# Embedding lookups, pairwise feature products and a three-layer scoring network

A Trainium2 kernel in raw Bass, and a series of changes to it. Each change is traced through the code, then its result is given.

The kernel scores 512 samples in four tiles of 128. Eight small tables are looked up on the PE as one-hot matmuls against a high and a low part of the table, and the other 18 are gathered by Pool DMAs, transposed on the PE in units of up to four and copied by ACT into `feat`. Gram matmuls on `feat` give all feature products, ACT and DVE drain them into `blocks`, DVE transposes them and picks the pairs, and three matmul layers follow. The list returned by `plan` fixes the stage order that PE, ACT and DVE each walk, and hand-placed semaphores order the engines against each other. `feat_ps` banks rotate by `turn` with `feat_copied`, and `gram_ps` serves first the hot sums and then the gram units.

## The inputs

The reference program's inputs, by name, type and shape:

~~~text
r_dense_features: float32 [512, 128]
ids: int32 [512, 26]
tbl_0: float32 [1000, 128]
tbl_1: float32 [1000, 128]
tbl_2: float32 [12500, 128]
tbl_3: float32 [12500, 128]
tbl_4: float32 [12500, 128]
tbl_5: float32 [1000, 128]
tbl_6: float32 [1000, 128]
tbl_7: float32 [12500, 128]
tbl_8: float32 [125000, 128]
tbl_9: float32 [1000, 128]
tbl_10: float32 [1000, 128]
tbl_11: float32 [12500, 128]
tbl_12: float32 [1250, 128]
tbl_13: float32 [1250, 128]
tbl_14: float32 [12500, 128]
tbl_15: float32 [12500, 128]
tbl_16: float32 [12500, 128]
tbl_17: float32 [1000, 128]
tbl_18: float32 [1000, 128]
tbl_19: float32 [12500, 128]
tbl_20: float32 [1250, 128]
tbl_21: float32 [1250, 128]
tbl_22: float32 [1000, 128]
tbl_23: float32 [1000, 128]
tbl_24: float32 [1000, 128]
tbl_25: float32 [1000, 128]
W_top1: float32 [607, 512]
b_top1: float32 [512]
W_top2: float32 [512, 256]
b_top2: float32 [256]
W_top3: float32 [256, 1]
~~~

## The kernel

This version passes the check below.

~~~python
from contextlib import ExitStack
import numpy as np
import concourse.bass as bass
from concourse import mybir
F32 = mybir.dt.float32
F32R = mybir.dt.float32r
I32 = mybir.dt.int32
ALU = mybir.AluOpType
ACT = mybir.ActivationFunctionType
P = 128
B, D = 512, 128
TABLES = 26
F = TABLES + 1
TILES = B // P
N1, N2 = 512, 256
C1, C2 = N1 // P, N2 // P
K_PAIR = (F - 1) // 2
F_CHUNK = 9
PAIR_CHUNKS = F // F_CHUNK
PAIR_ROWS = F_CHUNK * K_PAIR
PAIRS = F * (F - 1) // 2
FEATURE_PAD = 32
SQUARE_STRIDE = F + K_PAIR
SAMPLES = 4
GROUP = SAMPLES * F
GROUPS_IN_BANK = 512 // GROUP
UNIT_BANKS = 2
UNIT_GROUPS = GROUPS_IN_BANK * UNIT_BANKS
TILE_GROUPS = P // SAMPLES
GRAM_UNITS = TILE_GROUPS // UNIT_GROUPS
SMALL_ROWS, SMALL_CHUNKS = 1000, 8
SMALL_PARTS = SMALL_ROWS // SMALL_CHUNKS
HOT = 8
SLOTS = 3
DVE_CHUNKS = SMALL_CHUNKS - 1
DVE_ONEHOTS = 8
ACT_ONEHOTS = 2
WARM_UP = 10
ROWS_UNIT = 4
def plan(units):
    rows = [[("rows", t, q) for q in range(units)] for t in range(TILES)]
    order = []
    early = [("dense", 0, 0)] + rows[0] + rows[1]
    for k in range(HOT):
        order += [("hot", k, 0), early.pop(0)]
    order += early
    def gram(t, first, count):
        return [("gram", t, unit) for unit in range(first, first + count)]
    half = (units + 1) // 2
    order += gram(0, 0, 4) + [("square", 0, 0)] + rows[2][:half - 1]
    order += gram(1, 0, 2) + [("pairs", 0, 0)] + gram(1, 2, 1) + [("layer1", 0, 0)] + gram(1, 3, 1)
    order += [("square", 1, 0)] + rows[2][half - 1:] + [("layer2", 0, 0)]
    order += gram(2, 0, 1) + [("layer3", 0, 0)] + gram(2, 1, 1) + [("pairs", 1, 0)] + gram(2, 2, 1)
    order += [("layer1", 1, 0)] + gram(2, 3, 1) + [("square", 2, 0)] + rows[3][:1]
    order += [("layer2", 1, 0)] + rows[3][1:2] + [("layer3", 1, 0), ("pairs", 2, 0)] + rows[3][2:half]
    order += rows[3][half:] + gram(3, 0, 4) + [("square", 3, 0), ("layer1", 2, 0)]
    order += [("pairs", 3, 0), ("layer2", 2, 0), ("layer3", 2, 0)]
    order += [("layer1", 3, 0), ("layer2", 3, 0), ("layer3", 3, 0)]
    return order
def placed_features(hot, gathered):
    return [0] + [1 + i for i in gathered] + [1 + i for i in hot]
def split_tables(rows_of):
    hot = [i for i in range(TABLES) if rows_of[i] == SMALL_ROWS][:HOT]
    return hot, [i for i in range(TABLES) if i not in hot]
def build_tower(nc, dense, ids, ids_t, tables, w1, b1, w2, b2, w3, out):
    hot, gathered = split_tables([a.shape[0] for a in tables])
    units = [gathered[i:i + ROWS_UNIT] for i in range(0, len(gathered), ROWS_UNIT)]
    order = plan(len(units))
    turn = {}
    for stage in order:
        if stage[0] in ("dense", "rows", "pairs"):
            turn[stage] = len(turn)
    with ExitStack() as ctx:
        def sbuf(name, shape, dtype=F32):
            return ctx.enter_context(nc.sbuf_tensor(name, shape, dtype))
        def psum(name, cols=512):
            return ctx.enter_context(nc.psum_tensor(name, [P, cols], F32))
        def sem(name):
            return ctx.enter_context(nc.semaphore(name))
        index = sbuf("index", [P, TILES, TABLES], I32)
        ident = sbuf("ident", [P, P])
        row_of = sbuf("row_of", [P, SMALL_CHUNKS])
        minus_row = sbuf("minus_row", [P, 1])
        distance = sbuf("distance", [P, B])
        dense_sb = sbuf("dense_sb", [P, TILES, D])
        rows = sbuf("rows", [P, TILES, len(gathered), D])
        feat = sbuf("feat", [P, TILES, TILE_GROUPS, SAMPLES, FEATURE_PAD])
        dense_t = sbuf("dense_t", [P, B])
        table_raw = sbuf("table_raw", [P, SLOTS, SMALL_CHUNKS * D])
        ids_row = sbuf("ids_row", [P, SLOTS, B], I32)
        table_high = sbuf("table_high", [P, 2, SMALL_CHUNKS * D], F32R)
        table_low = sbuf("table_low", [P, 2, SMALL_CHUNKS * D], F32R)
        onehot = sbuf("onehot", [P, DVE_ONEHOTS + ACT_ONEHOTS, B], F32R)
        blocks = sbuf("blocks", [P, 2, F, 32])
        square = sbuf("square", [P, SQUARE_STRIDE * (F + 1)])
        pairs = sbuf("pairs", [P, 2, PAIRS])
        pairs_t = sbuf("pairs_t", [P, 2, PAIR_CHUNKS, P])
        hidden1 = sbuf("hidden1", [P, 2, C1, P])
        hidden2 = sbuf("hidden2", [P, 2, C2, P])
        w1_dense = sbuf("w1_dense", [P, 3, N1])
        w1_pairs = sbuf("w1_pairs", [P, PAIR_CHUNKS, N1])
        w2_sb = sbuf("w2_sb", [P, C1, N2])
        b1_sb = sbuf("b1_sb", [P, C1])
        b2_sb = sbuf("b2_sb", [P, C2])
        w3_sb = sbuf("w3_sb", [P, C2])
        y_sb = sbuf("y_sb", [1, B])
        feat_ps = [psum(f"feat_ps{i}") for i in range(2)]
        gram_ps = [psum(f"gram_ps{i}", 512 * UNIT_BANKS) for i in range(2)]
        act_ps = psum("act_ps")
        dve_ps = psum("dve_ps")
        y_col = (C1 // 2 + 1) * P
        ids_in = sem("ids_in")
        dense_in = sem("dense_in")
        table_in = [sem(f"table_in{i}") for i in range(SLOTS)]
        ids_row_in = [sem(f"ids_row_in{i}") for i in range(SLOTS)]
        weights_in = sem("weights_in")
        rows_in = [[sem(f"rows_in{t}_{q}") for q in range(len(units))] for t in range(TILES)]
        ident_zero = sem("ident_zero")
        ident_ready = sem("ident_ready")
        row_of_ready = sem("row_of_ready")
        minus_row_ready = sem("minus_row_ready")
        pad_ready = sem("pad_ready")
        w1_sum_ready = sem("w1_sum_ready")
        high_ready = sem("high_ready")
        low_ready = sem("low_ready")
        onehot_by_dve = sem("onehot_by_dve")
        distance_ready = sem("distance_ready")
        onehot_by_act = sem("onehot_by_act")
        onehot_used = sem("onehot_used")
        feat_ready = sem("feat_ready")
        feat_copied = sem("feat_copied")
        hot_copied = sem("hot_copied")
        gram_ready = sem("gram_ready")
        gram_by_act = sem("gram_by_act")
        gram_by_dve = sem("gram_by_dve")
        square_turned = sem("square_turned")
        square_ready = sem("square_ready")
        pairs_taken = sem("pairs_taken")
        layer1_ready = sem("layer1_ready")
        relu1_by_act = sem("relu1_by_act")
        relu1_by_dve = sem("relu1_by_dve")
        layer2_ready = sem("layer2_ready")
        relu2_by_act = sem("relu2_by_act")
        relu2_by_dve = sem("relu2_by_dve")
        layer3_ready = sem("layer3_ready")
        y_copied = sem("y_copied")
        y_out = sem("y_out")
        block = ctx.enter_context(nc.Block())
        def onehot_of(k, c):
            if c < DVE_CHUNKS:
                slot = (DVE_CHUNKS * k + c) % DVE_ONEHOTS
            else:
                slot = DVE_ONEHOTS + k % ACT_ONEHOTS
            return onehot[0:SMALL_PARTS, slot, :]
        def high_of(k):
            return table_high[0:SMALL_PARTS, k % 2, :]
        def low_of(k):
            return table_low[0:SMALL_PARTS, k % 2, :]
        def hidden1_ps(c):
            half = C1 // 2
            return (act_ps, dve_ps)[c // half][:, P * (c % half):P * (c % half + 1)]
        def hidden2_ps(c):
            return (act_ps, dve_ps)[c][:, C1 // 2 * P:(C1 // 2 + 1) * P]
        def feature_slot(f):
            return feat[:, :, :, :, f].rearrange("p t s j -> p t j s")
        def samples_of(bank):
            return bank[:, 0:B].rearrange("p (t j s) -> p t j s", t=TILES, j=SAMPLES)
        def gram_block(v, j):
            banks = gram_ps[v % 2][32 * j:32 * j + 32, :].rearrange("p (n c) -> p n c", n=UNIT_BANKS)
            own = banks[:, :, 0:GROUPS_IN_BANK * GROUP].rearrange("p n (i s g) -> p g n i s", s=SAMPLES, g=F)
            return own[:, :, :, :, j]
        def block_slot(t, q, j):
            dst = blocks[32 * j:32 * j + 32, t % 2, :, UNIT_GROUPS * q:UNIT_GROUPS * (q + 1)]
            return dst.rearrange("p g (n i) -> p g n i", n=UNIT_BANKS)
        @block.sync
        def _(sp):
            sp.dma_start(index[:, :, :], ids.rearrange("(t p) f -> p t f", p=P)).then_inc(ids_in, 16)
            for k, i in enumerate(hot):
                if k >= SLOTS:
                    sp.wait_ge(low_ready, k - SLOTS + 1)
                    sp.wait_ge(onehot_by_dve, DVE_CHUNKS * (k - SLOTS + 1))
                    sp.wait_ge(onehot_by_act, k - SLOTS + 1)
                sp.dma_start(ids_row[0:SMALL_PARTS, k % SLOTS, :],
                             ids_t[i:i + 1, :].broadcast_to((SMALL_PARTS, B))).then_inc(ids_row_in[k % SLOTS], 16)
                sp.dma_start(table_raw[0:SMALL_PARTS, k % SLOTS, :],
                             tables[i].rearrange("(p c) d -> p (c d)", c=SMALL_CHUNKS)).then_inc(table_in[k % SLOTS], 16)
                if k == 0:
                    sp.dma_start(dense_sb[:, :, :], dense.rearrange("(t p) d -> p t d", p=P)).then_inc(dense_in, 16)
            sp.dma_start(w1_dense[:, 0:2, :], w1[0:2 * D, :].rearrange("(c p) n -> p c n", p=P)).then_inc(weights_in, 16)
            sp.dma_start(w1_pairs[0:PAIR_ROWS, :, :],
                         w1[2 * D:2 * D + PAIRS, :].rearrange("(c p) n -> p c n", p=PAIR_ROWS)).then_inc(weights_in, 16)
            sp.dma_start(w2_sb[:, :, :], w2.rearrange("(c p) n -> p c n", p=P)).then_inc(weights_in, 16)
            sp.dma_start(b1_sb[:, :], b1).then_inc(weights_in, 16)
            sp.dma_start(b2_sb[:, :], b2).then_inc(weights_in, 16)
            sp.dma_start(w3_sb[:, :], w3).then_inc(weights_in, 16)
            sp.wait_ge(y_copied, TILES)
            sp.dma_start(out.rearrange("b o -> o b"), y_sb[:, :]).then_inc(y_out, 16)
            sp.wait_ge(y_out, 16)
        @block.gpsimd
        def _(pool):
            pool.iota(row_of[:, :], pattern=[[1, SMALL_CHUNKS]], base=0, channel_multiplier=SMALL_CHUNKS,
                      allow_small_or_imprecise_dtypes=True).then_inc(row_of_ready, 1)
            pool.iota(minus_row[:, :], pattern=[[1, 1]], base=-DVE_CHUNKS, channel_multiplier=-SMALL_CHUNKS,
                      allow_small_or_imprecise_dtypes=True).then_inc(minus_row_ready, 1)
            pool.memset(ident[:, :], 0.0).then_inc(ident_zero, 1)
            pool.wait_ge(ident_zero, 1)
            pool.affine_select(out=ident[:, :], in_=ident[:, :], compare_op=ALU.not_equal, fill=1.0, base=0,
                               pattern=[[-1, P]], channel_multiplier=1).then_inc(ident_ready, 1)
            pool.wait_ge(ids_in, 16)
            for t in range(TILES):
                for q, unit in enumerate(units):
                    for i in unit:
                        pool.indirect_dma_start(
                            out=rows[:, t, gathered.index(i), :], out_offset=None, in_=tables[i],
                            in_offset=bass.IndirectOffsetOnAxis(ap=index[:, t, i:i + 1], axis=0),
                        ).then_inc(rows_in[t][q], 16)
        @block.tensor
        def _(pe):
            def take_feat_bank(u):
                if u >= 2:
                    pe.wait_ge(feat_copied, u - 1)
                return feat_ps[u % 2]
            pe.wait_ge(ident_ready, 1)
            for _ in range(WARM_UP):
                pe.matmul(feat_ps[0][:, 0:P], ident[:, :], ident[:, :], start=True, stop=True)
            for stage in order:
                name, i, q = stage
                t = i
                if name == "dense":
                    pe.wait_ge(dense_in, 16)
                    bank = take_feat_bank(turn[stage])
                    for tile in range(TILES):
                        last = pe.transpose(bank[:, P * tile:P * (tile + 1)], dense_sb[:, tile, :], ident[:, :])
                    last.then_inc(feat_ready, 1)
                elif name == "hot":
                    bank = gram_ps[i % 2][:, 0:B]
                    if i >= 2:
                        pe.wait_ge(hot_copied, i - 1)
                    pe.wait_ge(high_ready, i + 1)
                    def wait_onehot(c):
                        if c < DVE_CHUNKS:
                            pe.wait_ge(onehot_by_dve, DVE_CHUNKS * i + c + 1)
                        else:
                            pe.wait_ge(onehot_by_act, i + 1)
                    def product(part, c):
                        return pe.matmul(bank, part[:, D * c:D * (c + 1)], onehot_of(i, c),
                                         start=(c == 0 and part is high), stop=(c == SMALL_CHUNKS - 1 and part is low))
                    high, low = high_of(i), low_of(i)
                    if i == 0:
                        for c in range(SMALL_CHUNKS):
                            wait_onehot(c)
                            product(high, c)
                        pe.wait_ge(low_ready, 1)
                        for c in range(SMALL_CHUNKS):
                            product(low, c).then_inc(onehot_used, 1)
                    else:
                        pe.wait_ge(low_ready, i + 1)
                        for c in range(SMALL_CHUNKS):
                            wait_onehot(c)
                            product(high, c)
                            product(low, c).then_inc(onehot_used, 1)
                elif name == "rows":
                    bank = take_feat_bank(turn[stage])
                    pe.wait_ge(rows_in[t][q], 16 * len(units[q]))
                    for n, table in enumerate(units[q]):
                        last = pe.transpose(bank[:, P * n:P * (n + 1)], rows[:, t, gathered.index(table), :], ident[:, :])
                    last.then_inc(feat_ready, 1)
                elif name == "gram":
                    if q == 0:
                        pe.wait_ge(feat_copied, 1 + turn["dense", 0, 0])
                        pe.wait_ge(hot_copied, HOT)
                        pe.wait_ge(feat_copied, 1 + max(turn[s] for s in turn if s[:2] == ("rows", t)))
                        pe.wait_ge(pad_ready, 1)
                    v = GRAM_UNITS * t + q
                    if v >= 2:
                        pe.wait_ge(gram_by_act, 2 * (v - 1))
                        pe.wait_ge(gram_by_dve, 2 * (v - 1))
                    for n in range(UNIT_GROUPS):
                        own = feat[:, t, UNIT_GROUPS * q + n, :, :]
                        at = 512 * (n // GROUPS_IN_BANK) + GROUP * (n % GROUPS_IN_BANK)
                        last = pe.matmul(gram_ps[v % 2][:, at:at + GROUP], own.rearrange("p j f -> p (j f)"),
                                         own[:, :, 0:F], start=True, stop=True)
                    last.then_inc(gram_ready, 1)
                elif name == "pairs":
                    bank = take_feat_bank(turn[stage])
                    pe.wait_ge(pairs_taken, t + 1)
                    for c in range(PAIR_CHUNKS):
                        last = pe.transpose(bank[0:PAIR_ROWS, P * c:P * (c + 1)],
                                            pairs[:, t % 2, PAIR_ROWS * c:PAIR_ROWS * (c + 1)], ident[:, :])
                    last.then_inc(feat_ready, 1)
                elif name == "layer1":
                    pe.wait_ge(weights_in, 6 * 16)
                    pe.wait_ge(w1_sum_ready, 1)
                    pe.wait_ge(feat_copied, turn["pairs", t, 0] + 1)
                    for c in range(C1):
                        if t >= 1 and c == 0:
                            pe.wait_ge(relu2_by_act, t)
                        if t >= 1 and c == C1 // 2:
                            pe.wait_ge(y_copied, t)
                        own = hidden1_ps(c)
                        cols = slice(P * c, P * (c + 1))
                        pe.matmul(own, w1_dense[:, 2, cols], dense_t[:, P * t:P * (t + 1)], start=True, stop=False)
                        for m in range(PAIR_CHUNKS):
                            last = pe.matmul(own, w1_pairs[0:PAIR_ROWS, m, cols], pairs_t[0:PAIR_ROWS, t % 2, m, :],
                                             start=False, stop=(m == PAIR_CHUNKS - 1))
                        last.then_inc(layer1_ready, 1)
                elif name == "layer2":
                    for c in range(C2):
                        for m in range(C1):
                            if c == 0 and m == 0:
                                pe.wait_ge(relu1_by_act, C1 // 2 * (t + 1))
                            if c == 0 and m == C1 // 2:
                                pe.wait_ge(relu1_by_dve, C1 // 2 * (t + 1))
                            last = pe.matmul(hidden2_ps(c), w2_sb[:, m, P * c:P * (c + 1)],
                                             hidden1[:, t % 2, m, :], start=(m == 0), stop=(m == C1 - 1))
                        last.then_inc(layer2_ready, 1)
                elif name == "layer3":
                    for m in range(C2):
                        if m == 0:
                            pe.wait_ge(relu2_by_act, t + 1)
                            pe.wait_ge(relu2_by_dve, t + 1)
                        last = pe.matmul(dve_ps[0:1, y_col:y_col + P], w3_sb[:, m:m + 1], hidden2[:, t % 2, m, :],
                                         start=(m == 0), stop=(m == C2 - 1))
                    last.then_inc(layer3_ready, 1)
        @block.scalar
        def _(act):
            def round_high(k):
                act.wait_ge(table_in[k % SLOTS], 16 * (k // SLOTS + 1))
                if k >= 2:
                    act.wait_ge(onehot_used, SMALL_CHUNKS * (k - 1))
                act.activation(high_of(k), table_raw[0:SMALL_PARTS, k % SLOTS, :], ACT.Copy).then_inc(high_ready, 1)
            def last_onehot(k):
                if k == 0:
                    act.wait_ge(minus_row_ready, 1)
                if k >= 1:
                    act.wait_ge(onehot_by_act, k)
                act.wait_ge(ids_row_in[k % SLOTS], 16 * (k // SLOTS + 1))
                act.activation(distance[0:SMALL_PARTS, :], ids_row[0:SMALL_PARTS, k % SLOTS, :], ACT.Abs,
                               bias=minus_row[0:SMALL_PARTS, :]).then_inc(distance_ready, 1)
                act.wait_ge(distance_ready, k + 1)
                if k >= ACT_ONEHOTS:
                    act.wait_ge(onehot_used, SMALL_CHUNKS * (k - ACT_ONEHOTS + 1))
                act.activation(onehot_of(k, DVE_CHUNKS), distance[0:SMALL_PARTS, :], ACT.Relu,
                               bias=1.0, scale=-1.0).then_inc(onehot_by_act, 1)
            round_high(0)
            last_onehot(0)
            for stage in order:
                name, i, q = stage
                t = i
                if name == "hot":
                    if i + 1 < HOT:
                        round_high(i + 1)
                        last_onehot(i + 1)
                    act.wait_ge(onehot_used, SMALL_CHUNKS * (i + 1))
                    act.activation(feature_slot(1 + len(gathered) + i), samples_of(gram_ps[i % 2]),
                                   ACT.Copy).then_inc(hot_copied, 1)
                elif name in ("dense", "rows", "pairs"):
                    u = turn[stage]
                    bank = feat_ps[u % 2]
                    act.wait_ge(feat_ready, u + 1)
                    if name == "dense":
                        act.activation(dense_t[:, :], bank[:, :], ACT.Copy)
                        act.activation(feature_slot(0), samples_of(bank), ACT.Copy).then_inc(feat_copied, 1)
                    elif name == "pairs":
                        if t >= 2:
                            act.wait_ge(layer1_ready, C1 * (t - 1))
                        act.activation(pairs_t[0:PAIR_ROWS, t % 2, :, :],
                                       bank[0:PAIR_ROWS, 0:PAIR_CHUNKS * P].rearrange("p (c b) -> p c b", b=P),
                                       ACT.Copy).then_inc(feat_copied, 1)
                    else:
                        first, count = 1 + ROWS_UNIT * q, len(units[q])
                        src = bank[:, 0:P * count].rearrange("p (f j s) -> p j s f", f=count, j=SAMPLES)
                        dst = feat[:, t, :, :, first:first + count].rearrange("p s j f -> p j s f")
                        act.activation(dst, src, ACT.Copy).then_inc(feat_copied, 1)
                elif name == "gram":
                    if t >= 2 and q == 0:
                        act.wait_ge(square_turned, t - 1)
                    v = GRAM_UNITS * t + q
                    act.wait_ge(gram_ready, v + 1)
                    for j in (2, 3):
                        act.activation(block_slot(t, q, j), gram_block(v, j), ACT.Copy).then_inc(gram_by_act, 1)
                elif name == "layer1":
                    act.wait_ge(weights_in, 6 * 16)
                    if t >= 2:
                        act.wait_ge(layer2_ready, C2 * (t - 1))
                    act.wait_ge(layer1_ready, C1 * t + C1 // 2)
                    for c in range(C1 // 2):
                        act.activation(hidden1[:, t % 2, c, :], hidden1_ps(c), ACT.Relu,
                                       bias=b1_sb[:, c:c + 1]).then_inc(relu1_by_act, 1)
                elif name == "layer2":
                    if t >= 2:
                        act.wait_ge(layer3_ready, t - 1)
                    act.wait_ge(layer2_ready, C2 * t + 1)
                    act.activation(hidden2[:, t % 2, 0, :], hidden2_ps(0), ACT.Relu,
                                   bias=b2_sb[:, 0:1]).then_inc(relu2_by_act, 1)
        @block.vector
        def _(dve):
            dve.memset(feat[:, :, :, :, F:FEATURE_PAD].rearrange("p t s j f -> p (t s j) f"), 0.0).then_inc(pad_ready, 1)
            for stage in order:
                name, i, q = stage
                t = i
                if name == "hot":
                    def subtract_high():
                        dve.wait_ge(table_in[i % SLOTS], 16 * (i // SLOTS + 1))
                        dve.wait_ge(high_ready, i + 1)
                        if i >= 2:
                            dve.wait_ge(onehot_used, SMALL_CHUNKS * (i - 1))
                        dve.tensor_tensor(low_of(i), table_raw[0:SMALL_PARTS, i % SLOTS, :], high_of(i).bitcast(F32),
                                          ALU.subtract).then_inc(low_ready, 1)
                    if i == 0:
                        dve.wait_ge(row_of_ready, 1)
                    else:
                        subtract_high()
                    dve.wait_ge(ids_row_in[i % SLOTS], 16 * (i // SLOTS + 1))
                    for c in range(DVE_CHUNKS):
                        old = DVE_CHUNKS * i + c - DVE_ONEHOTS
                        if old >= 0:
                            dve.wait_ge(onehot_used, SMALL_CHUNKS * (old // DVE_CHUNKS) + old % DVE_CHUNKS + 1)
                        dve.tensor_scalar(onehot_of(i, c), ids_row[0:SMALL_PARTS, i % SLOTS, :],
                                          row_of[0:SMALL_PARTS, c:c + 1], None, ALU.is_equal).then_inc(onehot_by_dve, 1)
                    if i == 0:
                        subtract_high()
                elif name == "gram":
                    v = GRAM_UNITS * t + q
                    dve.wait_ge(gram_ready, v + 1)
                    for j in (0, 1):
                        dve.tensor_copy(block_slot(t, q, j), gram_block(v, j)).then_inc(gram_by_dve, 1)
                elif name == "square":
                    dve.wait_ge(gram_by_act, 2 * GRAM_UNITS * (t + 1))
                    dve.wait_ge(gram_by_dve, 2 * GRAM_UNITS * (t + 1))
                    if t >= 1:
                        dve.wait_ge(pairs_taken, t)
                    own = square[:, 0:F * SQUARE_STRIDE].rearrange("p (g f) -> p g f", g=F)
                    dve.transpose(own[:, :, 0:FEATURE_PAD], blocks[:, t % 2, :, :]).then_inc(square_turned, 1)
                    dve.wait_ge(square_turned, t + 1)
                    dve.tensor_copy(own[:, F - K_PAIR:F, F:F + K_PAIR], own[:, F - K_PAIR:F, 0:K_PAIR])\
                       .then_inc(square_ready, 1)
                    dve.wait_ge(square_ready, t + 1)
                    if t >= 2:
                        dve.wait_ge(feat_copied, turn["pairs", t - 2, 0] + 1)
                    diagonals = square[:, 1:1 + F * (SQUARE_STRIDE + 1)].rearrange("p (f x) -> p f x", f=F)
                    dve.tensor_copy(pairs[:, t % 2, :].rearrange("p (f k) -> p f k", f=F), diagonals[:, :, 0:K_PAIR])\
                       .then_inc(pairs_taken, 1)
                    if t == 0:
                        dve.wait_ge(weights_in, 6 * 16)
                        dve.tensor_tensor(w1_dense[:, 2, :], w1_dense[:, 0, :], w1_dense[:, 1, :], ALU.add)\
                           .then_inc(w1_sum_ready, 1)
                elif name == "layer1":
                    if t >= 2:
                        dve.wait_ge(layer2_ready, C2 * (t - 1))
                    dve.wait_ge(layer1_ready, C1 * (t + 1))
                    for c in range(C1 // 2, C1):
                        dve.tensor_scalar(hidden1[:, t % 2, c, :], hidden1_ps(c), b1_sb[:, c:c + 1],
                                          0.0, ALU.add, ALU.max).then_inc(relu1_by_dve, 1)
                elif name == "layer2":
                    if t >= 2:
                        dve.wait_ge(layer3_ready, t - 1)
                    dve.wait_ge(layer2_ready, C2 * t + 2)
                    dve.tensor_scalar(hidden2[:, t % 2, 1, :], hidden2_ps(1), b2_sb[:, 1:2], 0.0, ALU.add,
                                      ALU.max).then_inc(relu2_by_dve, 1)
                elif name == "layer3":
                    dve.wait_ge(layer3_ready, t + 1)
                    dve.tensor_copy(y_sb[:, P * t:P * (t + 1)], dve_ps[0:1, y_col:y_col + P]).then_inc(y_copied, 1)
def w1_row_order(feature_at):
    upper = {}
    for f in range(F):
        for g in range(f + 1, F):
            upper[f, g] = D + len(upper)
    order = list(range(D)) + list(range(D + PAIRS, 2 * D + PAIRS))
    for f in range(F):
        for k in range(1, K_PAIR + 1):
            a, b = feature_at[f], feature_at[(f + k) % F]
            order.append(upper[min(a, b), max(a, b)])
    return np.array(order)
def kernel(**inputs):
    import concourse.bacc as bacc
    from concourse.bass_utils import run_bass_kernel_spmd
    nc = bacc.Bacc("TRN2", target_bir_lowering=False, num_devices=1)
    arrays = {}
    def given(name, a):
        a = np.ascontiguousarray(a)
        arrays[name] = a
        return nc.dram_tensor(name, a.shape, mybir.dt.from_np(a.dtype), kind="ExternalInput").ap()
    dense = given("dense", inputs["r_dense_features"])
    ids = given("ids", inputs["ids"])
    ids_t = given("ids_by_table", np.asarray(inputs["ids"]).T)
    tables = [given(f"table_{i}", inputs[f"tbl_{i}"]) for i in range(TABLES)]
    feature_at = placed_features(*split_tables([a.shape[0] for a in tables]))
    w1 = given("w_top1_by_pair", np.asarray(inputs["W_top1"])[w1_row_order(feature_at)])
    w2 = given("w_top2", inputs["W_top2"])
    b1 = given("b_top1_columns", np.asarray(inputs["b_top1"]).reshape(C1, P).T)
    b2 = given("b_top2_columns", np.asarray(inputs["b_top2"]).reshape(C2, P).T)
    w3 = given("w_top3_columns", np.asarray(inputs["W_top3"]).reshape(C2, P).T)
    out = nc.dram_tensor("y", (B, 1), F32, kind="ExternalOutput").ap()
    build_tower(nc, dense, ids, ids_t, tables, w1, b1, w2, b2, w3, out)
    result = run_bass_kernel_spmd(nc, [arrays], core_ids=[0])
    return result.results[0]["y"]
~~~

## The check

Each version is built for the chip and then run in the instruction-level simulator with its race detector on. The run must end, and the outputs must be finite and agree with the reference within bounds. A version can fail by a data race (a PSUM bank conflict among them), a semaphore race, a deadlock, NaN or inf, wrong values, a read of memory that it has not written, or a refusal by the build. The simulator fills memory that was never written with NaN and refuses most reads of bytes that still belong to an earlier tile.

## Change 1, to the kernel above

~~~diff
--- before.py
+++ after.py
@@ -267,8 +267,7 @@
                     last.then_inc(feat_ready, 1)
                 elif name == "gram":
                     if q == 0:
-                        pe.wait_ge(feat_copied, 1 + turn["dense", 0, 0])
-                        pe.wait_ge(hot_copied, HOT)
+                        pe.wait_ge(feat_copied, 1 + max(turn[s] for s in turn if s[0] in ("dense", "hot")))
                         pe.wait_ge(feat_copied, 1 + max(turn[s] for s in turn if s[:2] == ("rows", t)))
                         pe.wait_ge(pad_ready, 1)
                     v = GRAM_UNITS * t + q
~~~

The gram stage's two opening waits, on `feat_copied` for the dense copy and on `hot_copied` for all hot copies, become one `feat_copied` wait on the latest dense or hot entry in `turn`. Two things are to be checked: whether every hot copy into `feat` has landed before `gram(0, 0, 4)` reads it, and whether `gram_ps` is drained of hot sums before gram matmuls overwrite it.

`turn` holds only dense, rows and pairs stages, so the new wait is for 1 and names no hot copy. With 8 hot tables, 18 are gathered, which makes 5 row units per tile, and `early` places all units of tile 1 before the first gram stage. The PE stage just before it is `("rows", 1, 4)`, turn 10, whose `take_feat_bank` waits for `feat_copied` at 9. Turns 0 to 8 are dense, five units of tile 0 and three of tile 1, so the ninth increment is the copy of `("rows", 1, 2)`. ACT reaches it after `("hot", 7, 0)`. The Trainium skill's page "PSUM — Partial Sum Buffer" states that ScalarE's queue is strict FIFO, so all eight hot copies are in `feat` by then.

The last hot sums are 6 in `gram_ps[0]` and 7 in `gram_ps[1]`. Gram units 0 and 1 overwrite them without a `gram_by_act` or `gram_by_dve` wait, since `v >= 2` is false. The readers of those sums are hot copies 6 and 7, which the wait for 9 already covers, so both tensors are drained.

Verdict: it passes the check.

Result: the version passed the check.

## Change 2, to the kernel above

~~~diff
--- before.py
+++ after.py
@@ -40,16 +40,16 @@
 def plan(units):
     rows = [[("rows", t, q) for q in range(units)] for t in range(TILES)]
     order = []
-    early = [("dense", 0, 0)] + rows[0] + rows[1]
+    early = [("dense", 0, 0)] + rows[0] + rows[1][:2]
     for k in range(HOT):
         order += [("hot", k, 0), early.pop(0)]
     order += early
     def gram(t, first, count):
         return [("gram", t, unit) for unit in range(first, first + count)]
     half = (units + 1) // 2
-    order += gram(0, 0, 4) + [("square", 0, 0)] + rows[2][:half - 1]
+    order += gram(0, 0, 4) + [("square", 0, 0)] + rows[1][2:] + rows[2][:1]
     order += gram(1, 0, 2) + [("pairs", 0, 0)] + gram(1, 2, 1) + [("layer1", 0, 0)] + gram(1, 3, 1)
-    order += [("square", 1, 0)] + rows[2][half - 1:] + [("layer2", 0, 0)]
+    order += [("square", 1, 0)] + rows[2][1:] + [("layer2", 0, 0)]
     order += gram(2, 0, 1) + [("layer3", 0, 0)] + gram(2, 1, 1) + [("pairs", 1, 0)] + gram(2, 2, 1)
     order += [("layer1", 1, 0)] + gram(2, 3, 1) + [("square", 2, 0)] + rows[3][:1]
     order += [("layer2", 1, 0)] + rows[3][1:2] + [("layer3", 1, 0), ("pairs", 2, 0)] + rows[3][2:half]
~~~

The last row units of tile 1 move from before the first gram stages to after `square` 0, and one row unit of tile 2 moves later. Two things are to be checked: whether every row unit of tiles 1 and 2 is in `order` once, ahead of its tile's first gram stage, and whether `gram(0, 0, 4)` still waits for all hot copies to leave `gram_ps`.

`early` now holds 8 entries: dense, five units of tile 0 and units 0 and 1 of tile 1. The eight hot iterations pop them all. `rows[1][2:]` then adds units 2, 3 and 4 after `square` 0, and `rows[2][:1]` with `rows[2][1:]` gives tile 2 its five units, each once. Tile 1's units carry turns 6 to 10, so `gram(1, 0, 2)` waits for `feat_copied` at 11, and all five stand before it. Tile 2's carry 11 and 13 to 16, with `pairs` 0 at 12, so its gram waits for 17, and the last four units stand before `gram(2, 0, 1)`. PE and ACT walk one list, so `feat_ready` and `take_feat_bank` keep their counts.

At `gram(0, 0, 4)` the PE still has `pe.wait_ge(hot_copied, HOT)`, with `HOT` 8. ACT adds one per hot copy, and all eight precede its gram stages, each waiting for `onehot_used` from PE hot stages that also come earlier. The wait is met only when sums 6 and 7 have left `gram_ps[0]` and `gram_ps[1]`. Tile 0 also waits for `feat_copied` at 6, its fifth unit, which is already in `order`.

Verdict: it passes the check.

Result: the version passed the check.

## Change 3, to the kernel above

~~~diff
--- before.py
+++ after.py
@@ -40,7 +40,7 @@
 def plan(units):
     rows = [[("rows", t, q) for q in range(units)] for t in range(TILES)]
     order = []
-    early = [("dense", 0, 0)] + rows[0] + rows[1]
+    early = [("dense", 0, 0)] + rows[0] + rows[1][:2]
     for k in range(HOT):
         order += [("hot", k, 0), early.pop(0)]
     order += early
~~~

The `early` list in `plan` now takes only the first two row units of tile 1, and the rest of `plan` is as before. Two things are to be checked: whether every row unit of tile 1 appears in `order` before `gram(1, 0, 2)`, and whether the `feat_copied` wait built from `turn` covers every feature column of `feat` that tile 1's gram matmuls read.

`early` now holds 8 entries: dense, five units of tile 0, and `("rows", 1, 0)` and `("rows", 1, 1)`. Eight hot iterations pop them all, and `order += early` adds nothing. The later lines add slices of `rows[2]` and `rows[3]` only. Units 2, 3 and 4 of tile 1 are therefore in no engine's order: Pool still gathers their table rows, but no PE transpose and no ACT copy runs for them.

An ACT row copy writes columns from `1 + ROWS_UNIT * q`, so the three units would have written columns 9 to 18 of `feat` for tile 1. The other writers cover columns 0 (dense), 1 to 8 (units 0 and 1), 19 to 26 (hot) and 27 to 31 (the DVE memset). The gram wait takes the maximum over the `("rows", 1)` stages present in `turn`, which is turn 7, so it passes at `feat_copied` 8 and cannot hold the PE for stages that do not exist. Tile 0 is complete. The first matmul of `gram(1, 0, 2)` then reads `own = feat[:, t, UNIT_GROUPS * q + n, :, :]` with ten columns never written.

Verdict: it reads memory that it has not written, or goes out of bounds.

Result: the version read memory that it had not written, or went out of bounds.

~~~text
RuntimeError: Attempt to read data for sbuf tensor feat (id: 13) accessed memory that's partially uninitialized
~~~
